# A change to a kernel

A Trainium2 kernel in raw Bass. Each change is traced through the code before it is run; then its result is given, and at the end why.

## The inputs

From the reference program:

~~~python
kernel_name = 'mk_macaron_d1_jaxref_r8_a5b7fc'
~~~

The reference program's inputs, by name, type and shape:

~~~text
L0_attn_x: float32 [1, 1024, 256]
L0_attn_Wq: float32 [256, 256]
L0_attn_Wk: float32 [256, 256]
L0_attn_Wv: float32 [256, 256]
L0_attn_Wo: float32 [256, 256]
L0_attn_norm_w: float32 [256]
L0_ffn_gate_w: float32 [16, 256]
L0_ffn_sgate_w: float32 [1, 256]
L0_ffn_w13: float32 [16, 352, 256]
L0_ffn_w2: float32 [16, 256, 176]
L0_ffn_shared_gate_up_w: float32 [1408, 256]
L0_ffn_shared_down_w: float32 [256, 704]
~~~

## The kernel

This version passes the check below. Parts that the changes do not touch are left out, as marked.

~~~python
from contextlib import ExitStack
import numpy as np
import concourse.bass as bass
from concourse import mybir
F32 = mybir.dt.float32
I32 = mybir.dt.int32
ALU = mybir.AluOpType
ACT = mybir.ActivationFunctionType
AX = mybir.AxisListType
P = 128
N = 1024
D = 256
KD = D // P
NT = N // P
HALF = 512
NE, TOPK = 16, 4
FE, FS = 176, 704
KE = FE // 2
NC = NE + 1
CH = 64
NH = 2
LN_EPS, RMS_EPS = 1e-5, 1e-6
# ... lines 23 to 29 stand in the diff
UNITS = 2 * NJ
C_ID, C_TRI, C_LE, C_SE, C_ST, C_SLOT, C_TILE = 0, 128, 384, 512, 640, 768, 768 + TL
C_ALL = C_TILE + TL
I_TOK, I_DUMP = 0, NT
I_ALL = NT + TL
def spread(a, axis, n):
    a = a.unsqueeze(axis)
    shape = list(a.shape)
    shape[axis] = n
    return a.broadcast_to(shape)
def macaron(nc, x, w13, w2, wsh1, wsh2, wgate, wkqv, woT, normw, consts, iconsts, out):
    ctx = ExitStack()
    def sb(name, shape, dt=F32):
        return ctx.enter_context(nc.sbuf_tensor(name, shape, dt))
    def sem(name):
        return ctx.enter_context(nc.semaphore(name))
    with ctx:
        ps = ctx.enter_context(nc.psum_tensor("ps", [P, 8, HALF], F32))
        slots_dram = nc.dram_tensor("slots", [SLOTS, ROW], F32, kind="Internal").ap()
        sums_dram = [[nc.dram_tensor(f"sums{f}_{a}", [N + P, D], F32, kind="Internal").ap() for a in range(NA)]
# ... lines 50 to 52 left out
        X = sb("X", [P, NT, D])
        XR = sb("XR", [P, NT, ROW])
        XT = sb("XT", [P, KD, N])
# ... lines 56 to 59 left out
        WG = sb("WG", [P, KD, NC])
        WA = sb("WA", [P, KD, 3 * D])
        WO = sb("WO", [P, NH, D])
        nw = sb("nw", [P, NH])
        eps_ln = sb("eps_ln", [P, 1])
        eps_rms = sb("eps_rms", [P, 1])
        one = sb("one", [P, 1])
        ones = sb("ones", [P, P])
        zeros = sb("zeros", [P, ROW])
        warm = sb("warm", [P, HALF], mybir.dt.bfloat16)
        st6 = sb("st6", [P, NT, 6])
        mv = sb("mv", [P, NT, 2])
        lnv = sb("lnv", [P, NT])
        rstd = sb("rstd", [P, NT])
# ... lines 74 to 102 left out
        xt = [area(2048 + h * D, D) for h in range(2)]
        sg = [area(2560 + h * FE, FE) for h in range(2)]
        hm = [area(2560 + (2 + h) * FE, FE) for h in range(2)]
        ht = [ar[0:KE, 3264 + h * D:3264 + (h + 1) * D] for h in range(2)]
        xs_all = sb("xs", [P, NX * ROW])
# ... lines 108 to 115 stand in the diff
        E1 = sb("E1", [P, NH, N])
        V = back
        steps = sb("steps", [P, D])
# ... lines 119 to 126 stand in the diff
        rl = sb("rl", [P, NT])
        rr = sb("rr", [P, NT])
        ident = cst[:, C_ID:C_ID + P]
        tri2 = cst[:, C_TRI:C_TRI + NH * P].bitcast(I32)
# ... lines 131 to 137 left out
        s_x = [sem(f"s_x{q}") for q in range(4)]
        s_cst, s_wg, s_ws, s_we, s_wa, s_fill, s_zero, s_out = (
            sem(n) for n in "s_cst s_wg s_ws s_we s_wa s_fill s_zero s_out".split())
        s_set, s_ids = sem("s_set"), sem("s_ids")
        s_mv, s_ln, s_rs, s_xn, s_tp, s_xc = (sem(n) for n in "s_mv s_ln s_rs s_xn s_tp s_xc".split())
        s_lg, s_lgc, s_ex, s_sgx, s_sel, s_rank, s_pos, s_disp, s_tab, s_chain = (
            sem(n) for n in "s_lg s_lgc s_ex s_sgx s_sel s_rank s_pos s_disp s_tab s_chain".split())
        s_ug, s_uu, s_usi, s_uh, s_u2, s_xsh = (sem(n) for n in "s_ug s_uu s_usi s_uh s_u2 s_xsh".split())
        s_xs = [sem(f"s_xs{i}") for i in range(NX)]
        s_tx, s_xtc, s_l1, s_sil, s_hm, s_ht, s_htc, s_l2, s_y = (
            sem(n) for n in "s_tx s_xtc s_l1 s_sil s_hm s_ht s_htc s_l2 s_y".split())
# ... lines 149 to 156 stand in the diff
        block = ctx.enter_context(nc.Block())
        def wait(eng, s, v):
            if v > 0:
                eng.wait_ge(s, v)
        def half(h):
            return slice(h * HALF, (h + 1) * HALF)
        def tok(t):
            return slice(t * P, (t + 1) * P)
# ... lines 165 to 175 stand in the diff
            return len(range(a, TL, NA))
        @block.sync
        def _(sp):
            for q in range(4):
                sp.dma_start(X[:, 2 * q:2 * q + 2, :], x[:, 2 * q:2 * q + 2, :]).then_inc(s_x[q], 16)
            sp.dma_start(cst[:, :], consts).then_inc(s_cst, 16)
            sp.dma_start(ics[:, :], iconsts).then_inc(s_cst, 16)
            sp.dma_start(WG[:, :, :], wgate).then_inc(s_wg, 16)
            sp.dma_start(WS1[:, :, :, :], wsh1).then_inc(s_ws, 16)
            sp.dma_start(WS2[:, :, :], wsh2).then_inc(s_ws, 16)
            sp.wait_ge(s_set, 1)
            sp.dma_start(slots_dram.rearrange("(t p) n -> p t n", p=P), spread(zeros[:, :], 1, TL)).then_inc(s_fill, 16)
            for e in range(0, NE, 4):
                sp.dma_start(W13[:, e:e + 4, :, :], w13[:, e:e + 4, :, :]).then_inc(s_we, 16)
# ... lines 190 to 196 stand in the diff
            sp.dma_start(nw[:, :], normw).then_inc(s_wa, 16)
            for f in range(2):
                sp.wait_ge(s_disp, 16 * NT * TOPK * (f + 1))
                for i in range(TL):
                    wait(sp, s_hm, TL * f + i - NX + 1)
# ... lines 202 to 211 stand in the diff
            sp.wait_ge(s_out, 16 * NT)
        @block.tensor
        def _(pe):
            def keep_warm(n, bank):
                for _ in range(n):
# ... lines 217 to 223 stand in the diff
            def logits(f, t):
                pe.wait_ge(s_xc, NT * 2 * f + t + 1)
                for k in range(KD):
                    mm = pe.matmul(ps[:, 2, t * NC:(t + 1) * NC], XT[:, k, tok(t)], WG[:, k, :], start=k == 0, stop=k == KD - 1)
                if t == NT - 1:
                    mm.then_inc(s_lg, 1)
            def ranks(f):
                pe.wait_ge(s_sel, f + 1)
                pe.matmul(ps[:, 3, 0:NT * NE], ones[:, :], upto[:, :, :].rearrange("p e t -> p t e"), start=True, stop=False)
                pe.matmul(ps[:, 3, 0:NT * NE], minus_later, gt[:, :, :].rearrange("p t e -> p (t e)"), start=False, stop=True)
                pe.matmul(ps[:, 3, NT * NE:NT * NE + NE], ones[:, :], upto[:, :, NT - 1], start=True, stop=True).then_inc(s_rank, 1)
            def unit_in(f, u):
# ... lines 236 to 238 left out
                wait(pe, s_uh, UNITS * f + u - 1)
                last = j == NJ - 1
                for k in range(KD):
                    mm = pe.matmul(ps[:, 4 + u % 2, :], WS1[:, k, 2 * (NJ - 1) if last else j, :], XT[:, k, half(h)],
                                   start=k == 0, stop=k == KD - 1)
                mm.then_inc(s_ug, 1)
                if not last:
                    for k in range(KD):
                        mm = pe.matmul(ps[:, 6 + u % 2, :], WS1[:, k, NJ - 1 + j, :], XT[:, k, half(h)],
                                       start=k == 0, stop=k == KD - 1)
                    mm.then_inc(s_uu, 1)
            def unit_out(f, u):
# ... lines 251 to 257 left out
                rows = slice(0, LAST if j == NJ - 1 else P)
                for i in range(4):
                    mm = pe.matmul(ps[:, 2 * h + i // 2, i % 2 * D:(i % 2 + 1) * D], Hs[u % 2][rows, tok(i)], WS2[rows, j, :],
                                   start=j == 0 and i % 2 == 0, stop=j == NJ - 1, skip_group_check=True)
                mm.then_inc(s_u2, 1)
            def slot_turn(f, i):
# ... lines 264 to 267 left out
                for k in range(KD):
                    mm = pe.transpose(ps[:, i % 2, k * P:(k + 1) * P], xs[i % NX][:, k * P:(k + 1) * P], ident)
                mm.then_inc(s_tx, 1)
            def slot_in(f, i, e):
# ... lines 272 to 278 left out
                for k in range(KD):
                    w = W13[:, bass.ds(e, 1), k, :].rearrange("p a n -> p (a n)")
                    mm = pe.matmul(ps[:, 4 + i % 2, 0:2 * FE], xt[i % 2][:, k * P:(k + 1) * P], w, start=k == 0, stop=k == KD - 1)
                mm.then_inc(s_l1, 1)
            def slot_hidden(f, i):
                pe.wait_ge(s_hm, TL * f + i + 1)
                wait(pe, s_htc, TL * f + i - 1)
                for c in range(2):
                    mm = pe.transpose(ps[0:KE, 6 + i % 2, c * P:(c + 1) * P], hm[i % 2][:, c * KE:(c + 1) * KE], ident)
                mm.then_inc(s_ht, 1)
            def slot_out(f, i, e):
                if i < 2:
                    pe.wait_ge(s_xsh, NT * (f + 1))
                wait(pe, s_y, TL * f + i - 1)
                pe.wait_ge(s_htc, TL * f + i + 1)
                for c in range(2):
                    w = W2[:, bass.ds(e, 1), c, :].rearrange("p a n -> p (a n)")
                    mm = pe.matmul(ps[:, 2 + i % 2, 0:D], ht[i % 2][:, c * P:(c + 1) * P], w, start=c == 0, stop=c == 1)
                mm.then_inc(s_l2, 1)
            def expert(i):
# ... lines 299 to 312 stand in the diff
                unit_out(f, 0)
                for u in range(2, UNITS):
                    unit_in(f, u)
                    unit_out(f, u - 1)
# ... lines 317 to 332 left out
            def attention():
                pe.wait_ge(s_wa, 48)
                for t in range(NT):
                    turned(1, t)
                def project(h, e, cols, bank, done):
                    for k in range(KD):
                        mm = pe.matmul(ps[:, bank + 2 * h + e, :], WA[:, k, cols + e * P:cols + (e + 1) * P], XT[:, k, half(h)],
                                       start=k == 0, stop=k == KD - 1)
                    mm.then_inc(done, 1)
                for cols, bank, done in ((0, 0, a_kp), (D, 4, a_qp)):
                    for h in range(2):
                        pe.wait_ge(s_xc, NT + (4 * h + 4 if cols == 0 else NT))
# ... lines 345 to 415 stand in the diff
            attention()
            ffn(1)
# ... lines 418 to 442 stand in the diff
                sgate = ps[:, 2, 0:NT * NC].rearrange("p (t c) -> p t c", c=NC)[:, :, NE]
                act.activation(sgt[:, :], sgate, ACT.Exp, scale=-1.0).then_inc(s_sgx, 1)
            def unit(f, u):
                act.wait_ge(s_ug, UNITS * f + u + 1)
                wait(act, s_uh, UNITS * f + u - 1)
                rows = slice(0, LAST if u % NJ == NJ - 1 else P)
                act.activation(Sg[u % 2][rows, :], ps[rows, 4 + u % 2, :], ACT.Silu).then_inc(s_usi, 1)
            def slots(f):
                def turned(i):
                    act.wait_ge(s_tx, TL * f + i + 1)
                    wait(act, s_l1, TL * f + i - 1)
                    act.activation(xt[i % 2], ps[:, i % 2, 0:D], ACT.Copy).then_inc(s_xtc, 1)
                def silu(i):
                    act.wait_ge(s_l1, TL * f + i + 1)
                    wait(act, s_hm, TL * f + i - 1)
                    act.activation(sg[i % 2], ps[:, 4 + i % 2, 0:FE], ACT.Silu).then_inc(s_sil, 1)
                turned(0)
                for i in range(TL):
                    silu(i)
# ... lines 462 to 468 stand in the diff
                slots(f)
# ... lines 470 to 503 stand in the diff
                    wait(act, f_y, t - 3)
                    out_t = ps[:, t % 2, 0:NH * P].rearrange("p (h n) -> p h n", h=NH)
# ... lines 506 to 539 stand in the diff
            act.preload_act_table_set("natural_log_exp_and_others")
            attention()
            ffn(1)
        @block.gpsimd
        def _(pool):
            def dispatch(f):
# ... lines 546 to 548 left out
                for t in range(NT):
                    for r in range(TOPK):
                        pool.indirect_dma_start(
                            out=slots_dram[:, :], out_offset=bass.IndirectOffsetOnAxis(ap=pos[:, t, r:r + 1], axis=0),
                            in_=XR[:, t, :], in_offset=None).then_inc(s_disp, 16)
            def gather_sums(f):
                pool.wait_ge(s_zero, 32 * NA)
                for i in range(TL):
                    a = i % NA
                    pool.wait_ge(s_y, TL * f + i + 1)
                    wait(pool, s_sum[a], 16 * (turns_of(a) * f + i // NA))
                    pool.indirect_dma_start(
                        out=sums_dram[f][a][:, :], out_offset=bass.IndirectOffsetOnAxis(ap=idx[:, i:i + 1], axis=0),
                        in_=ys[i % NY], in_offset=None, compute_op=ALU.add).then_inc(s_sum[a], 16)
            pool.memset(steps[:, :], 1.0).then_inc(a_steps, 1)
            pool.wait_ge(a_steps, 1)
            pool.memset(steps[:, :].rearrange("p (c n) -> p c n", n=CH)[:, :, 0], 0.0).then_inc(a_steps, 1)
# ... lines 566 to 587 stand in the diff
            dispatch(1)
            gather_sums(1)
        @block.vector
        def _(dve):
            chain = [0]
            def link(ins):
                chain[0] += 1
                ins.then_inc(s_chain, 1)
# ... lines 596 to 625 stand in the diff
                    dve.wait_ge(s_uu, ups(f, u))
                wait(dve, s_u2, UNITS * f + u - 1)
                if u % NJ < NJ - 1:
                    ins = dve.tensor_tensor(Hs[u % 2], ps[:, 6 + u % 2, :], Sg[u % 2], ALU.mult)
                else:
                    ins = dve.tensor_tensor(Hs[u % 2][0:LAST, :], ps[LAST:P, 4 + u % 2, :], Sg[u % 2][0:LAST, :], ALU.mult)
                ins.then_inc(s_uh, 1)
            def shared_sums(f, h):
                dve.wait_ge(s_u2, UNITS * f + NJ * (h + 1))
                for i in range(4):
                    t = 4 * h + i
                    dve.scalar_tensor_tensor(X[:, t, :], ps[:, 2 * h + i // 2, i % 2 * D:(i % 2 + 1) * D], gate[:, t:t + 1],
                                             X[:, t, :], ALU.mult, ALU.add).then_inc(s_xsh, 1)
            def choose(f):
                dve.wait_ge(s_lg, f + 1)
                logit = ps[:, 2, 0:NT * NC].rearrange("p (t c) -> p t c", c=NC)[:, :, 0:NE]
                link(dve.tensor_reduce(t1[:, :], logit, AX.X, ALU.max))
                dve.tensor_tensor(lg[:, :, :], logit, experts(t1[:, :]), ALU.subtract).then_inc(s_lgc, 1)
                dve.wait_ge(s_ex, f + 1)
                link(dve.tensor_reduce(t1[:, :], ex[:, :, :], AX.X, ALU.add))
                link(dve.reciprocal(t2[:, :], t1[:, :]))
                link(dve.tensor_tensor(pr[:, :, :], ex[:, :, :], experts(t2[:, :]), ALU.mult))
# ... lines 648 to 696 left out
            def slots(f):
# ... lines 698 to 700 left out
                def hidden(i, e):
# ... lines 702 to 705 left out
                    wait(dve, s_ht, TL * f + i - 1)
                    dve.scalar_tensor_tensor(hm[i % 2], ps[:, 4 + i % 2, FE:2 * FE], row[:, bass.ds(e + R_CF, 1)], sg[i % 2],
                                             ALU.mult, ALU.mult).then_inc(s_hm, 1)
                def turned(i):
                    dve.wait_ge(s_ht, TL * f + i + 1)
                    wait(dve, s_l2, TL * f + i - 1)
                    dve.tensor_copy(ht[i % 2], ps[0:KE, 6 + i % 2, 0:D]).then_inc(s_htc, 1)
                def result(i):
                    dve.wait_ge(s_l2, TL * f + i + 1)
                    if i >= NY:
                        a = (i - NY) % NA
                        dve.wait_ge(s_sum[a], 16 * (turns_of(a) * f + (i - NY) // NA + 1))
                    dve.tensor_copy(ys[i % NY], ps[:, 2 + i % 2, 0:D]).then_inc(s_y, 1)
                dve.wait_ge(s_tab, f + 1)
                e = expert(0)
                for i in range(TL):
                    hidden(i, e)
                    if i + 1 < TL:
                        e = expert(i + 1)
                    if i > 0:
# ... lines 726 to 740 stand in the diff
                unit(f, 0)
                unit(f, 1)
                tables(f)
                for u in range(2, NJ + 1):
                    unit(f, u)
                shared_sums(f, 0)
                for u in range(NJ + 1, UNITS):
# ... lines 748 to 755 stand in the diff
                    dve.tensor_tensor(Q[:, e, half(h)], ps[:, 4 + i, :], Q[:, e, half(h)], ALU.mult).then_inc(a_q, 1)
                for k in range(NH):
                    ins = dve.tensor_scalar(WO[:, k, :], WO[:, k, :], nw[:, k:k + 1], None, ALU.mult)
# ... lines 759 to 815 stand in the diff
            dve.memset(eps_ln[:, :], LN_EPS)
            dve.memset(eps_rms[:, :], RMS_EPS)
            dve.memset(one[:, :], 1.0).then_inc(s_set, 1)
# ... lines 819 to 832 stand in the diff
        return np.ascontiguousarray(w.reshape(-1, P, w.shape[1]).transpose(1, 0, 2))
    w13, w2 = a["L0_ffn_w13"], a["L0_ffn_w2"]
    sgu, sd = a["L0_ffn_shared_gate_up_w"], a["L0_ffn_shared_down_w"]
    whole = (NJ - 1) * P
    blocks = np.concatenate([sgu[:whole], sgu[FS:FS + whole], sgu[whole:FS], sgu[FS + whole:]])
# ... lines 838 to 844 stand in the diff
    c[:, C_TRI + P:C_TRI + 2 * P] = tri
    c[:, C_LE:C_LE + P] = -(s >= t).astype(np.float32)
    c[:, C_SE:C_SE + P] = t % NE != 0
    c[:, C_ST:C_ST + P] = t % NT != 0
    c[:, C_SLOT:C_SLOT + TL] = np.arange(TL) * P + s
    c[:, C_TILE:C_TILE + TL] = np.arange(TL)
    ic = np.zeros((P, I_ALL), np.int32)
    ic[:, I_TOK:I_TOK + NT] = np.arange(NT) * P + s
    ic[:, I_DUMP:I_DUMP + TL] = N + s
    return {
        "x": tiles(a["L0_attn_x"][0]),
        "w13": np.ascontiguousarray(w13.reshape(NE, 2 * FE, KD, P).transpose(3, 0, 2, 1)),
        "w2": np.ascontiguousarray(w2.reshape(NE, D, 2, KE).transpose(3, 0, 2, 1)),
        "wsh1": np.ascontiguousarray(wsh1),
        "wsh2": np.ascontiguousarray(wsh2),
        "wgate": tiles(np.concatenate([a["L0_ffn_gate_w"], a["L0_ffn_sgate_w"]]).T),
        "wkqv": tiles(np.concatenate([a["L0_attn_Wk"], a["L0_attn_Wq"], a["L0_attn_Wv"]]).T),
        "woT": tiles(a["L0_attn_Wo"].T),
        "normw": np.ascontiguousarray(a["L0_attn_norm_w"].reshape(NH, P).T),
# ... lines 864 to 876 left out
~~~

## The check

Each version is built for the chip and then run in the instruction-level simulator with its race detector on. The run must end, and the outputs must be finite and agree with the reference within bounds. A version can fail by a data race, a semaphore race, a deadlock, NaN or inf, wrong values, a read of memory that it has not written, or a refusal by the build. The simulator fills memory that was never written with NaN and refuses most reads of bytes that still belong to an earlier tile.

## Change 1, to the kernel above

~~~diff
--- before.py
+++ after.py
@@ -23,7 +23,7 @@
 TL = (TOPK * N + NE * (P - 1)) // P
 SLOTS = TL * P
 R_CF, R_ID, ROW = D, D + NE, D + NE + 4
-NA = 3
+NA = 2
 NX, NY = 3, 4
 NJ = 6
 LAST = FS - (NJ - 1) * P
@@ -108,8 +108,7 @@
         xs = [xs_all[:, i * ROW:(i + 1) * ROW] for i in range(NX)]
         ys = [area(3776 + i * D, D) for i in range(NY)]
         back = sb("back", [P, NT, D])
-        acb = [back[:, i * NA:(i + 1) * NA, :] for i in range(2)]
-        tmp = [back[:, 2 * NA + i, :] for i in range(2)]
+        acb = [back[:, i * 2 * NA:(i + 1) * 2 * NA, :].rearrange("p (a t) n -> p a t n", a=NA) for i in range(2)]
         A = area(0, 2 * N).rearrange("p (h n) -> p h n", h=NH)
         K = area(2 * N, 2 * N).rearrange("p (h n) -> p h n", h=NH)
         Q = area(4 * N, 2 * N).rearrange("p (h n) -> p h n", h=NH)
@@ -119,8 +118,12 @@
         Kg = [sb(f"Kg{p}", [P, NH, P]) for p in range(2)]
         Qd = [sb(f"Qd{p}", [P, NH, P]) for p in range(4)]
         Kt = [sb(f"Kt{p}", [P, D]) for p in range(2)]
-        U = [xs_all[:, i * D:(i + 1) * D].rearrange("p (h n) -> p h n", h=NH) for i in range(3)]
-        ST = [sb(f"ST{i}", [P, NH, P]) for i in range(6)]
+        U = [xs_all[:, i * D:(i + 1) * D].rearrange("p (h n) -> p h n", h=NH) for i in range(2)]
+        ST = [sb(f"ST{i}", [P, NH, P]) for i in range(3)]
+        lf = sb("lf", [P, NH, NT])
+        ls = sb("ls", [P, NH, NT])
+        lm = sb("lm", [P, NH, NT])
+        G = sb("G", [P, NH, NT])
         SM = [sb(f"SM{p}", [P, NH * P]) for p in range(3)]
         OT = [sb(f"OT{p}", [P, NH, P]) for p in range(4)]
         Os = [cmp[:, p * 16:(p + 1) * 16, :].rearrange("p t e -> p (t e)").rearrange("p (h n) -> p h n", h=NH) for p in range(2)]
@@ -149,8 +152,8 @@
         s_sum = [sem(f"s_sum{a}") for a in range(NA)]
         s_acb = [sem(f"s_acb{i}") for i in range(2)]
         s_tmp, s_xu = sem("s_tmp"), sem("s_xu")
-        a_kp, a_qp, a_sk, a_sq, a_q, a_wo = (sem("a_" + n) for n in "kp qp sk sq q wo".split())
-        a_steps, a_g, a_L, a_f, a_A, a_e = (sem("a_" + n) for n in "steps g L f A e".split())
+        a_kp, a_qp, a_sk, a_s2, a_sq, a_q, a_wo = (sem("a_" + n) for n in "kp qp sk s2 sq q wo".split())
+        a_steps, a_L, a_K, a_A, a_e = (sem("a_" + n) for n in "steps L K A e".split())
         a_vp, a_v, a_kg, a_qk, a_c, a_kt, a_sc, a_kv, a_sm, a_u, a_st, a_o, a_ow = (
             sem("a_" + n) for n in "vp v kg qk c kt sc kv sm u st o ow".split())
         f_sq, f_y, f_ln, f_r = (sem("f_" + n) for n in "sq y ln r".split())
@@ -165,11 +168,10 @@
         def quarter(q):
             return slice(q * D, (q + 1) * D)
         def t_bank(c, t):
-            return (6 if c == 1 else 0) + t % 2
-        def kv_bank(c):
-            return ps[:, 6 + c, 0:NH * P].rearrange("p (h n) -> p h n", h=NH)
-        def chunk_end(h, g):
-            return E1[:, h, (g + 1) * CH - 1:(g + 1) * CH]
+            return (t % 2, 6 + t % 2, 3)[c]
+        B_KT, B_SC, B_KV, B_Y = 4, 5, 6, 7
+        def rates_to(c, t):
+            return NT // 2 * c + (t // 2 + 1 if c < 2 else t + 1)
         def ups(f, u):
             return (NJ - 1) * (2 * f + u // NJ) + min(u % NJ + 1, NJ - 1)
         def turns_of(a):
@@ -190,7 +192,7 @@
             sp.dma_start(W2[:, :, :, :], w2).then_inc(s_we, 16)
             for f in range(2):
                 for a in range(NA):
-                    sp.dma_start(sums_dram[f][a].rearrange("(t p) n -> p t n", p=P),
+                    sp.dma_start(sums_dram[f][a][:, :].rearrange("(t p) n -> p t n", p=P),
                                  spread(zeros[:, 0:D], 1, NT + 1)).then_inc(s_zero, 16)
             sp.dma_start(WA[:, :, :], wkqv).then_inc(s_wa, 16)
             sp.dma_start(WO[:, :, :], woT).then_inc(s_wa, 16)
@@ -202,10 +204,11 @@
                     sp.dma_start(xs[i % NX], slots_dram[tok(i), :]).then_inc(s_xs[i % NX], 16)
                 for a in range(NA):
                     sp.wait_ge(s_sum[a], 16 * turns_of(a) * (f + 1))
-                for t in range(NT):
-                    wait(sp, s_tmp, NT * f + t - 1)
+                for q in range(NT // 2):
+                    wait(sp, s_xu, NT * 2 * f + 2 * q - 2 if q >= 2 else 0)
                     for a in range(NA):
-                        sp.dma_start(acb[t % 2][:, a, :], sums_dram[f][a][tok(t), :]).then_inc(s_acb[t % 2], 16)
+                        rows = sums_dram[f][a][2 * q * P:(2 * q + 2) * P, :].rearrange("(t p) n -> p t n", p=P)
+                        sp.dma_start(acb[q % 2][:, a, :, :], rows).then_inc(s_acb[q % 2], 16)
             for t in range(NT):
                 sp.wait_ge(s_xu, 2 * NT + t + 1)
                 sp.dma_start(out[tok(t), :], X[:, t, :]).then_inc(s_out, 16)
@@ -217,7 +220,7 @@
                     pe.matmul(ps[:, bank, :], warm[:, 0:P], warm[:, :], start=True, stop=True)
             def turned(c, t):
                 pe.wait_ge(s_xn, NT * c + t + 1)
-                wait(pe, s_xc, NT * c + t - 1)
+                wait(pe, s_xc, NT * c + t - (1 if c < 2 else 0))
                 for k in range(KD):
                     mm = pe.transpose(ps[:, t_bank(c, t), k * P:(k + 1) * P], XR[:, t, k * P:(k + 1) * P], ident)
                 mm.then_inc(s_tp, 1)
@@ -299,14 +302,14 @@
                 return nc.values_load(tab[0:1, i:i + 1], engines=[mybir.EngineType.PE], min_val=0, max_val=NE - 1,
                                       skip_runtime_bounds_check_because="a count of tiles, held at the last expert's number")
             def ffn(f):
-                for t in range(NT + 1):
-                    if t < NT:
-                        if f == 0 and t == 0:
-                            pe.wait_ge(s_cst, 32)
-                            pe.wait_ge(s_wg, 16)
-                        turned(2 * f, t)
-                    if t > 0:
-                        logits(f, t - 1)
+                if f == 0:
+                    pe.wait_ge(s_cst, 32)
+                    pe.wait_ge(s_wg, 16)
+                    for t in range(NT + 1):
+                        if t < NT:
+                            turned(0, t)
+                        if t > 0:
+                            logits(0, t - 1)
                 unit_in(f, 0)
                 unit_in(f, 1)
                 ranks(f)
@@ -345,71 +348,72 @@
                         for e in range(NH):
                             project(h, e, cols, bank, done)
                 for t in range(NT):
-                    pe.wait_ge(a_sk, t // 2 + 1)
                     for k in range(KD):
                         mm = pe.matmul(ps[:, t // 2, t % 2 * D:(t % 2 + 1) * D], XT[:, k, tok(t)], WA[:, k, 2 * D:3 * D],
                                        start=k == 0, stop=k == KD - 1)
                     if t % 2 == 1:
                         mm.then_inc(a_vp, 1)
                 pe.wait_ge(a_q, 4)
-                keep_warm(8, 4)
-                pe.wait_ge(a_v, NT // 2)
-                def turn_k(t, p):
+                keep_warm(8, B_KT)
+                def turn_k(t):
                     pe.wait_ge(a_kg, t + 1)
                     wait(pe, a_kt, t)
                     for h in range(NH):
-                        mm = pe.transpose(ps[:, 3, h * P:(h + 1) * P], Kg[p][:, h, :], ident)
+                        mm = pe.transpose(ps[:, B_KT, h * P:(h + 1) * P], Kg[t % 2][:, h, :], ident)
                     mm.then_inc(a_c, 1)
-                def scores(t, p):
+                def scores(t):
                     pe.wait_ge(a_qk, t + 1)
                     wait(pe, a_sm, t)
                     for h in range(NH):
-                        mm = pe.matmul(ps[:, 2, h * P:(h + 1) * P], Kg[p][:, h, :], Qd[t % 4][:, h, :], start=True, stop=True)
+                        mm = pe.matmul(ps[:, B_SC, h * P:(h + 1) * P], Kg[t % 2][:, h, :], Qd[t % 4][:, h, :], start=True, stop=True)
                     mm.then_inc(a_sc, 1)
-                def kv(t, p):
+                def kv(t):
                     pe.wait_ge(a_kt, t + 1)
-                    wait(pe, a_u, 2 * t)
+                    pe.wait_ge(a_v, t // 2 + 1)
+                    wait(pe, a_u, t)
                     for h in range(NH):
-                        for c in range(2):
-                            r = slice(c * CH, (c + 1) * CH)
-                            mm = pe.matmul(kv_bank(c)[:, h, :], Kt[p][r, h * P:(h + 1) * P], V[r, t, h * P:(h + 1) * P],
-                                           start=True, stop=True)
+                        mm = pe.matmul(ps[:, B_KV, h * P:(h + 1) * P], Kt[t % 2][:, h * P:(h + 1) * P], V[:, t, h * P:(h + 1) * P],
+                                       start=True, stop=True)
                     mm.then_inc(a_kv, 1)
                 def outputs(t):
                     pe.wait_ge(a_sm, t + 1)
                     wait(pe, a_ow, t - 1)
-                    pe.wait_ge(a_st, 2 * t + 1)
+                    pe.wait_ge(a_v, max(t // 2, t % 2) + 1)
+                    wait(pe, a_st, t)
                     for h in range(NH):
                         to = ps[:, t % 2, h * P:(h + 1) * P]
-                        mm = pe.matmul(to, V[:, t, h * P:(h + 1) * P], SM[t % 3][:, h * P:(h + 1) * P],
-                                       start=True, stop=False, skip_group_check=True)
-                        for c in range(2):
-                            g = 2 * t + c
-                            if g > 0:
-                                mm = pe.matmul(to[:, c * CH:(c + 1) * CH], ST[g % 6][:, h, :], Qd[t % 4][:, h, c * CH:(c + 1) * CH],
-                                               start=False, stop=c == 1, skip_group_check=True)
+                        mm = pe.matmul(to, V[:, t, h * P:(h + 1) * P], SM[t % 3][:, h * P:(h + 1) * P], start=True, stop=t == 0)
+                        if t > 0:
+                            mm = pe.matmul(to, ST[t % 3][:, h, :], Qd[t % 4][:, h, :], start=False, stop=True)
                     mm.then_inc(a_o, 1)
                 def product(t):
                     if t == 0:
                         pe.wait_ge(a_wo, 1)
                     pe.wait_ge(a_ow, t + 1)
+                    wait(pe, s_xu, NT + t if t > 0 else 0)
+                    for k in range(NH):
+                        pe.matmul(ps[:, B_Y, 0:D], OT[t % 4][:, k, :], WO[:, k, :], start=k == 0, stop=k == NH - 1)
                     pe.wait_ge(f_sq, t + 1)
-                    wait(pe, s_xu, NT + t - 1)
                     for k in range(NH):
-                        pe.matmul(ps[:, 4 + t % 2, 0:D], OT[t % 4][:, k, :], WO[:, k, :], start=k == 0, stop=k == NH - 1)
-                    for k in range(NH):
-                        mm = pe.matmul(ps[:, 4 + t % 2, D:D + 1], Os[t % 2][:, k, :], ones[:, 0:1], start=k == 0, stop=k == NH - 1)
+                        mm = pe.matmul(ps[:, B_Y, D:D + 1], Os[t % 2][:, k, :], ones[:, 0:1], start=k == 0, stop=k == NH - 1)
                     mm.then_inc(f_y, 1)
-                for t in range(NT + 3):
-                    if t < NT:
-                        turn_k(t, t % 2)
-                        scores(t, t % 2)
-                    if 1 <= t <= NT:
-                        kv(t - 1, (t - 1) % 2)
-                    if 2 <= t < NT + 2:
-                        outputs(t - 2)
-                    if t >= 3:
-                        product(t - 3)
+                for i in range(NT + 6):
+                    if i < NT:
+                        turn_k(i)
+                    if 1 <= i < NT:
+                        kv(i - 1)
+                    if i < NT:
+                        scores(i)
+                    if 1 <= i <= NT:
+                        outputs(i - 1)
+                    if 2 <= i < NT + 2:
+                        product(i - 2)
+                    if i == 5:
+                        pe.wait_ge(a_v, NT // 2)
+                    if 5 <= i < NT + 5:
+                        turned(2, i - 5)
+                    if i >= 6:
+                        logits(1, i - 6)
             pe.wait_ge(s_set, 1)
             keep_warm(6, 3)
             ffn(0)
@@ -418,25 +422,25 @@
         @block.scalar
         def _(act):
             chain = [0]
+            def rates(c, t, n):
+                some = slice(t, t + n)
+                act.wait_ge(s_mv, NT * c + t + n)
+                act.activation(lnv[:, some], mv[:, some, 1], ACT.Ln, bias=eps_ln[:, :]).then_inc(s_ln, 1)
+                act.wait_ge(s_ln, rates_to(c, t))
+                act.activation(rstd[:, some], lnv[:, some], ACT.Exp, scale=-0.5).then_inc(s_rs, 1)
+            def copied(c, t):
+                act.wait_ge(s_tp, NT * c + t + 1)
+                src = ps[:, t_bank(c, t), 0:D].rearrange("p (k n) -> p k n", k=KD)
+                act.activation(XT[:, :, tok(t)], src, ACT.Copy).then_inc(s_xc, 1)
             def norm(c):
-                def rates(q):
-                    two = slice(2 * q, 2 * q + 2)
-                    act.wait_ge(s_mv, NT * c + 2 * q + 2)
-                    act.activation(lnv[:, two], mv[:, two, 1], ACT.Ln, bias=eps_ln[:, :]).then_inc(s_ln, 1)
-                    act.wait_ge(s_ln, NT // 2 * c + q + 1)
-                    act.activation(rstd[:, two], lnv[:, two], ACT.Exp, scale=-0.5).then_inc(s_rs, 1)
-                def copied(t):
-                    act.wait_ge(s_tp, NT * c + t + 1)
-                    src = ps[:, t_bank(c, t), 0:D].rearrange("p (k n) -> p k n", k=KD)
-                    act.activation(XT[:, :, tok(t)], src, ACT.Copy).then_inc(s_xc, 1)
-                rates(0)
-                rates(1)
+                rates(c, 0, 2)
+                rates(c, 2, 2)
                 for q in range(2, 4):
-                    copied(2 * q - 4)
-                    copied(2 * q - 3)
-                    rates(q)
+                    copied(c, 2 * q - 4)
+                    copied(c, 2 * q - 3)
+                    rates(c, 2 * q, 2)
                 for t in range(4, NT):
-                    copied(t)
+                    copied(c, t)
             def router(f):
                 act.wait_ge(s_lgc, f + 1)
                 act.activation(ex[:, :, :], lg[:, :, :], ACT.Exp).then_inc(s_ex, 1)
@@ -462,7 +466,8 @@
                     if i + 1 < TL:
                         turned(i + 1)
             def ffn(f):
-                norm(2 * f)
+                if f == 0:
+                    norm(0)
                 router(f)
                 for u in range(UNITS):
                     unit(f, u)
@@ -470,34 +475,39 @@
             def attention():
                 norm(1)
                 act.preload_act_table(ACT.Sigmoid)
-                for to, bank, done, out_done in ((A, 0, a_kp, a_sk), (Q, 4, a_qp, a_sq)):
-                    for h in range(2):
-                        for e in range(NH):
-                            act.wait_ge(done, 2 * h + e + 1)
-                            act.activation(to[:, e, half(h)], ps[:, bank + 2 * h + e, :], ACT.Sigmoid).then_inc(out_done, 1)
+                for i in range(5):
+                    if i < 4:
+                        h, e = i // 2, i % 2
+                        act.wait_ge(a_kp, i + 1)
+                        act.activation(A[:, e, half(h)], ps[:, i, :], ACT.Sigmoid).then_inc(a_sk, 1)
+                    if i > 0:
+                        h, e = (i - 1) // 2, (i - 1) % 2
+                        act.wait_ge(a_sk, i)
+                        act.activation(E1[:, e, half(h)], A[:, e, half(h)], ACT.Sigmoid).then_inc(a_s2, 1)
+                for i in range(4):
+                    h, e = i // 2, i % 2
+                    act.wait_ge(a_qp, i + 1)
+                    act.activation(Q[:, e, half(h)], ps[:, 4 + i, :], ACT.Sigmoid).then_inc(a_sq, 1)
                 act.preload_act_table_set("natural_log_exp_and_others")
                 def logs(q):
-                    g = A[:, :, quarter(q)]
-                    act.wait_ge(a_sk, 4)
-                    act.activation(g, g, ACT.Exp, scale=-1.0).then_inc(a_g, 1)
-                    act.wait_ge(a_g, q + 1)
-                    act.activation(g, g, ACT.Ln, bias=one[:, :]).then_inc(a_L, 1)
-                    act.wait_ge(a_L, q + 1)
-                    act.activation(K[:, :, quarter(q)], g, ACT.Exp, scale=-1.0).then_inc(a_f, 1)
+                    act.wait_ge(a_s2, 4 if q > 1 else 2)
+                    act.activation(A[:, :, quarter(q)], E1[:, :, quarter(q)], ACT.Ln).then_inc(a_L, 1)
                 def decays(q):
                     act.wait_ge(a_A, q + 1)
                     a = A[:, :, quarter(q)]
-                    act.activation(E1[:, :, quarter(q)], a, ACT.Exp, scale=-1.0)
-                    act.activation(a, a, ACT.Exp).then_inc(a_e, 1)
-                def turned(t, p):
+                    some = slice(max(2 * q, 1), 2 * q + 2)
+                    act.activation(E1[:, :, quarter(q)], a, ACT.Exp)
+                    act.activation(G[:, :, some], lm[:, :, some], ACT.Exp)
+                    act.activation(a, a, ACT.Exp, scale=-1.0).then_inc(a_e, 1)
+                def keys(t):
                     act.wait_ge(a_c, t + 1)
                     wait(act, a_kv, t - 1)
-                    act.activation(Kt[p][:, :], ps[:, 3, 0:D], ACT.Copy).then_inc(a_kt, 1)
-                def states(g):
-                    act.wait_ge(a_u, g)
-                    wait(act, a_o, (g - 6) // 2 + 1)
+                    act.activation(Kt[t % 2][:, :], ps[:, B_KT, 0:D], ACT.Copy).then_inc(a_kt, 1)
+                def state(t):
+                    act.wait_ge(a_u, t)
+                    wait(act, a_o, t - 2)
                     for h in range(NH):
-                        ins = act.activation(ST[g % 6][:, h, :], U[(g - 1) % 3][:, h, :], ACT.Copy, scale=chunk_end(h, g - 1))
+                        ins = act.activation(ST[t % 3][:, h, :], U[(t - 1) % 2][:, h, :], ACT.Copy, scale=G[:, h, t:t + 1])
                     ins.then_inc(a_st, 1)
                 def outputs(t):
                     act.wait_ge(a_o, t + 1)
@@ -506,34 +516,34 @@
                     act.activation(OT[t % 4][:, :, :], out_t, ACT.Copy).then_inc(a_ow, 1)
                 def rms(t):
                     act.wait_ge(f_y, t + 1)
-                    act.activation(rl[:, t:t + 1], ps[:, 4 + t % 2, D:D + 1], ACT.Ln, bias=eps_rms[:, :], scale=1.0 / D).then_inc(f_ln, 1)
+                    act.activation(rl[:, t:t + 1], ps[:, B_Y, D:D + 1], ACT.Ln, bias=eps_rms[:, :], scale=1.0 / D).then_inc(f_ln, 1)
                     act.wait_ge(f_ln, t + 1)
                     act.activation(rr[:, t:t + 1], rl[:, t:t + 1], ACT.Exp, scale=-0.5).then_inc(f_r, 1)
-                def step(t):
-                    if t < NT:
-                        turned(t, t % 2)
-                    if 1 <= t <= NT:
-                        states(2 * t - 1)
-                        if t < NT:
-                            states(2 * t)
-                    if 2 <= t < NT + 2:
-                        outputs(t - 2)
-                    if t >= 4:
-                        rms(t - 4)
+                def step(i):
+                    if i < NT:
+                        keys(i)
+                    if 4 <= i < NT + 4:
+                        rates(2, i - 4, 1)
+                    if 1 <= i < NT:
+                        state(i)
+                    if 1 <= i <= NT:
+                        outputs(i - 1)
+                    if 5 <= i < NT + 5:
+                        copied(2, i - 5)
+                    if 2 <= i < NT + 2:
+                        rms(i - 2)
                 logs(0)
+                logs(1)
                 decays(0)
-                logs(1)
+                logs(2)
+                logs(3)
+                decays(1)
                 step(0)
-                decays(1)
+                decays(2)
                 step(1)
-                logs(2)
-                step(2)
-                decays(2)
-                logs(3)
-                step(3)
                 decays(3)
-                for t in range(4, NT + 4):
-                    step(t)
+                for i in range(2, NT + 5):
+                    step(i)
             act.preload_act_table_set("natural_log_exp_and_others")
             act.wait_ge(s_set, 1)
             ffn(0)
@@ -566,22 +576,23 @@
             def attention():
                 def grown(t):
                     pool.wait_ge(a_e, t // 2 + 1)
+                    pool.wait_ge(a_K, t // 4 + 1)
                     wait(pool, a_sc, t - 1)
                     pool.tensor_tensor(Kg[t % 2][:, :, :], K[:, :, tok(t)], A[:, :, tok(t)], ALU.mult).then_inc(a_kg, 1)
                 def decayed(t):
+                    pool.wait_ge(a_q, 2 * (t // 4) + 2)
                     wait(pool, a_o, t - 3)
                     pool.tensor_tensor(Qd[t % 4][:, :, :], Q[:, :, tok(t)], E1[:, :, tok(t)], ALU.mult).then_inc(a_qk, 1)
                 def squares(t):
                     pool.wait_ge(a_ow, t + 1)
                     wait(pool, f_y, t - 1)
                     pool.tensor_tensor(Os[t % 2], OT[t % 4][:, :, :], OT[t % 4][:, :, :], ALU.mult).then_inc(f_sq, 1)
-                pool.wait_ge(a_q, 4)
-                for t in range(NT + 3):
-                    if t < NT:
-                        grown(t)
-                        decayed(t)
-                    if t >= 3:
-                        squares(t - 3)
+                for i in range(NT + 2):
+                    if i < NT:
+                        grown(i)
+                        decayed(i)
+                    if i >= 2:
+                        squares(i - 2)
             dispatch(0)
             gather_sums(0)
             attention()
@@ -596,30 +607,26 @@
                 dve.wait_ge(s_chain, chain[0])
             def experts(a):
                 return spread(a, 2, NE)
-            def norm(c):
-                def stats(t):
-                    if c == 0:
-                        dve.wait_ge(s_x[t // 2], 16)
-                    else:
-                        dve.wait_ge(s_xu, NT * (c - 1) + t + 1)
-                    link(dve.bn_stats(st6[:, t, :], X[:, t, :]))
-                    dve.bn_aggr(mv[:, t, :], st6[:, t, :]).then_inc(s_mv, 1)
-                def scale(t):
-                    dve.wait_ge(s_rs, NT // 2 * c + t // 2 + 1)
-                    dve.wait_ge(s_mv, NT * c + t + 1)
-                    dve.tensor_scalar(XR[:, t, 0:D], X[:, t, :], mv[:, t, 0:1], rstd[:, t:t + 1], ALU.subtract, ALU.mult).then_inc(s_xn, 1)
-                return stats, scale
-            def norm_all(c):
-                stats, scale = norm(c)
-                for t in range(4):
-                    stats(t)
-                for q in range(2, 4):
-                    scale(2 * q - 4)
-                    scale(2 * q - 3)
-                    stats(2 * q)
-                    stats(2 * q + 1)
-                for t in range(4, NT):
-                    scale(t)
+            def stats(c, t):
+                if c == 0:
+                    dve.wait_ge(s_x[t // 2], 16)
+                else:
+                    dve.wait_ge(s_xu, NT * (c - 1) + t + 1)
+                link(dve.bn_stats(st6[:, t, :], X[:, t, :]))
+                dve.bn_aggr(mv[:, t, :], st6[:, t, :]).then_inc(s_mv, 1)
+            def scale(c, t):
+                dve.wait_ge(s_rs, rates_to(c, t))
+                dve.wait_ge(s_mv, NT * c + t + 1)
+                dve.tensor_scalar(XR[:, t, 0:D], X[:, t, :], mv[:, t, 0:1], rstd[:, t:t + 1], ALU.subtract, ALU.mult).then_inc(s_xn, 1)
+            def norm(c, added):
+                for t in range(NT):
+                    added(t)
+                    stats(c, t)
+                    if t >= 3 and t % 2 == 1:
+                        scale(c, t - 3)
+                        scale(c, t - 2)
+                scale(c, NT - 2)
+                scale(c, NT - 1)
             def unit(f, u):
                 dve.wait_ge(s_usi, UNITS * f + u + 1)
                 if u % NJ < NJ - 1:
@@ -726,15 +733,13 @@
                         result(i - 1)
                     turned(i)
                 result(TL - 1)
-            def combine(f):
-                for t in range(NT):
-                    dve.wait_ge(s_acb[t % 2], 16 * NA * (NT // 2 * f + t // 2 + 1))
-                    wait(dve, s_xu, 2 * NT * f + t - 1)
-                    dve.tensor_tensor(tmp[t % 2], acb[t % 2][:, 0, :], acb[t % 2][:, 1, :], ALU.add)
-                    dve.wait_ge(s_xsh, NT * f + t + 1)
-                    dve.tensor_tensor(X[:, t, :], X[:, t, :], acb[t % 2][:, 2, :], ALU.add).then_inc(s_tmp, 1)
-                    dve.wait_ge(s_tmp, NT * f + t + 1)
-                    dve.tensor_tensor(X[:, t, :], X[:, t, :], tmp[t % 2], ALU.add).then_inc(s_xu, 1)
+            def combine(f, t):
+                q = t // 2
+                dve.wait_ge(s_acb[q % 2], 16 * NA * (NT // 4 * f + q // 2 + 1))
+                dve.wait_ge(s_xsh, NT * f + t + 1)
+                dve.tensor_tensor(X[:, t, :], X[:, t, :], acb[q % 2][:, 0, t % 2, :], ALU.add).then_inc(s_tmp, 1)
+                dve.wait_ge(s_tmp, NT * f + t + 1)
+                dve.tensor_tensor(X[:, t, :], X[:, t, :], acb[q % 2][:, 1, t % 2, :], ALU.add).then_inc(s_xu, 1)
             def ffn(f):
                 choose(f)
                 places(f)
@@ -748,8 +753,10 @@
                     unit(f, u)
                 shared_sums(f, 1)
                 slots(f)
-                combine(f)
             def attention():
+                for h in range(2):
+                    dve.wait_ge(a_s2, 2 * h + 2)
+                    dve.tensor_scalar(K[:, :, half(h)], E1[:, :, half(h)], -1.0, 1.0, ALU.mult, ALU.add).then_inc(a_K, 1)
                 for i in range(4):
                     h, e = i // 2, i % 2
                     dve.wait_ge(a_sq, i + 1)
@@ -759,57 +766,55 @@
                 ins.then_inc(a_wo, 1)
                 dve.wait_ge(a_steps, 2)
                 def sums(q):
-                    dve.wait_ge(a_f, q + 1)
-                    f = K[:, :, quarter(q)]
-                    dve.tensor_scalar(f, f, -1.0, 1.0, ALU.mult, ALU.add)
+                    dve.wait_ge(a_L, q + 1)
                     for h in range(NH):
                         a = A[:, h, quarter(q)]
                         ins = dve.tensor_tensor_scan(a, steps[:, :], a, 0.0, ALU.mult, ALU.add)
-                    ins.then_inc(a_A, 1)
+                    link(ins)
+                    a = A[:, :, quarter(q)].rearrange("p h (t n) -> p h t n", n=P)
+                    two = slice(2 * q, 2 * q + 2)
+                    dve.tensor_copy(ls[:, :, two], a[:, :, :, P - 1])
+                    link(dve.tensor_copy(lf[:, :, two], a[:, :, :, CH - 1]))
+                    dve.tensor_tensor(a[:, :, :, 0:CH], a[:, :, :, 0:CH], spread(lf[:, :, two], 3, CH), ALU.subtract)
+                    some = slice(max(2 * q, 1), 2 * q + 2)
+                    past = slice(max(2 * q, 1) - 1, 2 * q + 1)
+                    dve.tensor_tensor(lm[:, :, some], ls[:, :, past], lf[:, :, some], ALU.add).then_inc(a_A, 1)
                 def values(b):
                     dve.wait_ge(a_vp, b + 1)
                     dve.tensor_copy(V[:, 2 * b:2 * b + 2, :], ps[:, b, :].rearrange("p (t n) -> p t n", n=D)).then_inc(a_v, 1)
                 def masked(t):
                     dve.wait_ge(a_sc, t + 1)
                     wait(dve, a_o, t - 2)
-                    dve.copy_predicated(SM[t % 3][:, :], tri2, ps[:, 2, 0:NH * P]).then_inc(a_sm, 1)
-                def sums_to(g):
-                    if g % 2 == 0:
-                        dve.wait_ge(a_kv, g // 2 + 1)
-                    wait(dve, a_st, g - 2)
-                    kv = kv_bank(g % 2)
-                    if g == 0:
+                    dve.copy_predicated(SM[t % 3][:, :], tri2, ps[:, B_SC, 0:NH * P]).then_inc(a_sm, 1)
+                def summed(t):
+                    dve.wait_ge(a_kv, t + 1)
+                    wait(dve, a_st, t - 1)
+                    kv = ps[:, B_KV, 0:NH * P].rearrange("p (h n) -> p h n", h=NH)
+                    if t == 0:
                         dve.tensor_copy(U[0], kv).then_inc(a_u, 1)
-                        return
-                    dve.wait_ge(a_u, g)
-                    for h in range(NH):
-                        ins = dve.scalar_tensor_tensor(U[g % 3][:, h, :], U[(g - 1) % 3][:, h, :], chunk_end(h, g - 1), kv[:, h, :],
-                                                       ALU.mult, ALU.add)
-                    ins.then_inc(a_u, 1)
+                    else:
+                        dve.wait_ge(a_u, t)
+                        for h in range(NH):
+                            ins = dve.scalar_tensor_tensor(U[t % 2][:, h, :], U[(t - 1) % 2][:, h, :], G[:, h, t:t + 1], kv[:, h, :],
+                                                           ALU.mult, ALU.add)
+                        ins.then_inc(a_u, 1)
                 def added(t):
                     dve.wait_ge(f_r, t + 1)
-                    dve.scalar_tensor_tensor(X[:, t, :], ps[:, 4 + t % 2, 0:D], rr[:, t:t + 1], X[:, t, :],
+                    dve.scalar_tensor_tensor(X[:, t, :], ps[:, B_Y, 0:D], rr[:, t:t + 1], X[:, t, :],
                                              ALU.mult, ALU.add).then_inc(s_xu, 1)
-                def step(t):
-                    if t < NT:
-                        masked(t)
-                    if 1 <= t <= NT:
-                        sums_to(2 * t - 2)
-                        if t < NT:
-                            sums_to(2 * t - 1)
-                    if t >= 4:
-                        added(t - 4)
-                sums(0)
-                for b in range(4):
-                    values(b)
-                sums(1)
-                step(0)
-                step(1)
-                sums(2)
-                step(2)
-                sums(3)
-                for t in range(3, NT + 4):
-                    step(t)
+                for q in range(4):
+                    sums(q)
+                    values(q)
+                for i in range(NT + 4):
+                    if i < NT:
+                        masked(i)
+                    if 1 <= i < NT:
+                        summed(i - 1)
+                    if 3 <= i < NT + 3:
+                        added(i - 3)
+                        stats(2, i - 3)
+                    if i >= 4:
+                        scale(2, i - 4)
             dve.memset(zeros[:, :], 0.0)
             dve.memset(warm[:, :], 0.0)
             dve.memset(ones[:, :], 1.0)
@@ -819,14 +824,15 @@
             for a in range(3):
                 dve.memset(SM[a][:, :], 0.0)
             dve.memset(XR[:, :, R_ID:ROW], 0.0)
-            norm_all(0)
+            norm(0, lambda t: None)
             dve.wait_ge(s_cst, 32)
             dve.tensor_copy(XR[:, :, R_ID:R_ID + 1].bitcast(I32), token_no.unsqueeze(2)).then_inc(s_ids, 1)
             ffn(0)
-            norm_all(1)
+            norm(1, lambda t: combine(0, t))
             attention()
-            norm_all(2)
             ffn(1)
+            for t in range(NT):
+                combine(1, t)
 def layout(inputs):
     a = {k: np.asarray(v) for k, v in inputs.items()}
     def tiles(w):
@@ -838,7 +844,7 @@
     wsh1 = blocks.reshape(2 * NJ - 1, P, KD, P).transpose(3, 2, 0, 1)
     wsh2 = np.concatenate([sd.T, np.zeros((NJ * P - FS, D), sd.dtype)]).reshape(NJ, P, D).transpose(1, 0, 2)
     s, t = np.arange(P)[:, None], np.arange(P)[None, :]
-    tri = ((s // CH == t // CH) & (s <= t)).astype(np.float32)
+    tri = (s <= t).astype(np.float32)
     c = np.zeros((P, C_ALL), np.float32)
     c[:, C_ID:C_ID + P] = np.eye(P)
     c[:, C_TRI:C_TRI + P] = tri
~~~

### Trace

1. Hunks in order.
 - `NA` goes 3 to 2 (sums_dram, s_sum, s_acb counts). `acb` becomes two [P,2,2,D] views of `back`; `tmp` goes.
 - `U` shrinks to 2, `ST` to 3; `lf, ls, lm, G` are new.
 - Semaphores: a_s2 and a_K appear; a_g and a_f go.
 - `t_bank` is now t%2, 6+t%2 or 3; B_KT, B_SC, B_KV, B_Y are 4, 5, 6, 7.
 - SP loads pairs of tiles.
 - PE: the third norm moves into attention, the `a_sk` wait before the V projection goes, kv becomes whole-tile, outputs and product are re-timed.
 - ACT: double sigmoid into E1, logs, decays, G, a new step order.
 - Pool: a_K and a_q waits enter grown and decayed.
 - DVE: combine is interleaved with norm(1), K comes from E1, `sums` is rebuilt, stats and scale of norm 2 sit inside attention.
 - `tri` becomes plain causal.

2. SP pair loads. `acb` uses 2*2*2 = 8 slices of `back`, which has NT = 8, so it fits. For f=0: q=0,1 load freely; q=2 waits s_xu >= 2 (tiles 0 and 1 combined, the readers of slot 0); q=3 waits 4. For f=1, q=2 waits 18, where s_xu stands at 16 before combine(1,0). The count 16*NA*(NT//4*f+q//2+1) is 32 for q=0, 64 for q=2, and 96 for f=1, q=0. Two DMAs per q give 32, and the next load of a slot waits on its consumption, so the increments cannot mix. V shares `back` with the f=1 loads. SP reaches those only after s_sum of the second ffn, whose slots depend on XR scaled inside attention and on PE work queued behind outputs(7). That reuse is ordered.

3. Combine into norm(1). combine(0,t) adds slice 0, increments s_tmp to t+1, waits, adds slice 1, and increments s_xu to t+1. `stats(1,t)` waits s_xu >= t+1. For t=3, scale(1,0) and scale(1,1) need s_rs >= rates_to(1,0) = 4+1 = 5. ACT's rates(1,0,2) needs s_mv >= 10, which stats(1,1) provides. After t=7 come scale 4,5, then 6,7. ACT's rates(1,6,2) sits after copied(1,2) and copied(1,3), whose scales were issued at t=5. No cycle arises.

4. Transposes of c=1 use banks 6 and 7. The earlier users there are the `hidden` transposes, read by DVE into ht before DVE starts norm(1); PE's s_xn wait carries that order. The Q projections into banks 6 and 7 wait s_xc >= 16, after every copied(1,t). Closed by `pe.wait_ge(s_xc, NT + ... NT)`.

5. K projection: bank + 2h + e gives banks 0, 1, 2, 3, each with an a_kp increment. PE then runs Q into 4, 5, 6, 7, and then V: t=0,1 into bank 0, t=2,3 into bank 1, t=6,7 into bank 3.
 The reader of bank 0 is `act.activation(A[:, e, half(h)], ps[:, i, :], ACT.Sigmoid).then_inc(a_sk, 1)`, with i=0. What holds V's first matmul, `ps[:, t // 2, ...]` with start=True, until that read is over?
 The deleted line was `pe.wait_ge(a_sk, t // 2 + 1)`. Nothing takes its place inside the `for t in range(NT)` loop.

6. Look for an indirect edge. After the K projections PE's only waits are s_xc >= 16, twice. Those increments come from `copied(1, t)`, all inside norm(1), and ACT issues norm(1) before `preload_act_table(ACT.Sigmoid)` and before any sigmoid. So s_xc = 16 says nothing about the reads of banks 0..3.
 The a_kp wait runs from PE to ACT, the wrong way. `pe.wait_ge(a_q, 4)` would imply the sigmoids, since a_q follows a_sq and ACT issues Q's sigmoids after K's, but it stands after the V loop. `project` holds no wait. a_v is waited on in kv and outputs, also later.
 Bank 0 at t=0, bank 1 at t=2, bank 2 at t=4 and bank 3 at t=6 are all written with no edge from ACT's read of the K projection. The four Q projections in between give time, not an order. The Trainium skill's PSUM page says accesses by two engines to one bank and quadrant must be guarded by a semaphore, and that the hardware does not arbitrate. This is an unordered write after read, and potentially a bank collision.

7. The reverse side: values(b) reads bank b after a_vp >= b+1, which is ordered behind PE, and does not help ACT's read.

8. E1 chain. ACT's second sigmoid waits a_sk >= i, and its a_s2 goes to DVE: K = 1 - E1 after a_s2 >= 2 and 4. decays(q) overwrites E1 only after a_A >= q+1, which DVE increments after both K operations in its FIFO. logs(0) waits a_s2 >= 2 (both e of half 0) and logs(2) waits 4. Ordered.

9. Algebra. `steps` is zero at each 64th column, so the scan restarts at column 64. ls is column 127 and lf column 63; subtracting lf from columns 0..63 refers the tile to its middle. G_t = exp(ls[t-1] + lf[t]) moves the state from one middle to the next. For q=0, `some` is 1:2 and `past` 0:1; for q=1, 2:4 and 1:3. G column 0 is never written, but U[0] is a copy and state starts at t=1, so it is never read. With f = sigmoid(sigmoid), ln f lies above -0.694, so 64 steps stay within 45 and exp stays finite.

10. Attention pipeline. At PE i=1: turn_k(1), kv(0), scores(1), outputs(0). ACT's step(1) state(1) waits a_u >= 1, from DVE summed(0) at i=1 after masked(1), whose scores(1) are already on PE's queue ahead of outputs(0). For a middle trip, product(3) at i=5 waits s_xu >= 11, added(2), which DVE issues at i=5 after masked(5); scores(5) precedes product(3) on PE. added(2) needs rms(2), in ACT step 4, behind rates(2,0), whose stats(2,0) comes at DVE i=3. At i=5 turned(2,0) waits s_xn >= 17, scale(2,0) at DVE i=4. Last, logits(1,7) at i=13 waits s_xc 24, ACT's copied(2,7) in step 12. No cycle.

11. Banks 4..7 after the Q phase: a_q >= 4 precedes keep_warm on bank 4. outputs use banks 0 and 1 after a_v >= max(t//2, t%2)+1, and `turned(2)` uses bank 3 after a_v >= 4. B_Y is rewritten only after s_xu >= NT+t, which follows f_r and thus rms's read. These hold.

12. Weighing: steps 2 to 4 and 8 to 11 give orders for the rebuilt parts, while steps 5 and 6 leave four PSUM banks rewritten by PE with nothing behind ACT's sigmoid reads. The missing edge exists on every schedule, though the values may come out right when ACT is quick. The forecast is a race report on ps bank 0, between the first V matmul and the K sigmoid; no earlier deadlock or refusal was found.

Verdict before the run: it fails with a data race (chance of passing: 10 in 100).

### Result

The version failed with a data race.

~~~text
PsumBankConflict: PSUM bank conflict (core 0): PE WRITE(ps) and the earlier Activation READ(ps) both use PSUM bank 0, partitions 0-31, and nothing orders them: the earlier instruction is Activation instruction #141 and engine PE is only synchronized with Activation instructions through #140.
Prior Instruction I-5392 : ACT Activation wait:S[a_kp]>=1 out=[dt.float32@ar_set:[[6144, 128], [1, 512]]] in=[dt.float32@ps_set:[[4096, 128], [1, 512]], 0, 1, 0] func=ActivationFunctionType.Sigmoid  update:S[a_sk]++1
Current Instruction I-2563 :  PE Matmult out=[dt.float32@ps_set:[[4096, 128], [1, 256]]] in=[dt.float32@WA_set+512:[[1536, 128], [1, 256]], dt.float32@XT_set:[[2048, 128], [1, 128]]] start_tensor_calc=True stop_tensor_calc=False tile_size=(128, 128) tile_position=(0, 0) 
  F
~~~

## Trying a fix

Steps 5 and 6 found it: the Matmult, `WA_set+512` at t=0, is the first V projection into bank 0; Activation #141 is the first K sigmoid, `S[a_sk]++1`. PE is synchronized only through #140. The deleted `a_sk` wait, counted per bank, supplies the missing edge for all four banks.

~~~diff
--- before.py
+++ after.py
@@ -349,4 +349,5 @@
                             project(h, e, cols, bank, done)
                 for t in range(NT):
+                    pe.wait_ge(a_sk, t // 2 + 1)
                     for k in range(KD):
                         mm = pe.matmul(ps[:, t // 2, t % 2 * D:(t % 2 + 1) * D], XT[:, k, tok(t)], WA[:, k, 2 * D:3 * D],
~~~

ACT's sigmoid i reads bank i and raises `a_sk` to i+1, so a wait for t//2+1 covers exactly the bank that tile t rewrites. Those sigmoids need only `a_kp` and earlier `a_sk` or `a_s2` work, and the Q projections are already queued, so no cycle appears. The new order of the attention loop was never reached by the failed run and could hide a second fault; the printed waits there appear sufficient, which leaves a modest risk. Chance of passing: 87 in 100.

The patched version passed the check.

The run confirms that the restored wait removes the reported conflict and that the rest of the change then passes, though the patched version was not run on a chip. The patch cures the fault. It puts the deleted line back unchanged, so the first V write into each bank again waits for the K sigmoid that reads that bank; the rest of the change stays.

## Why change 1 failed

The rule is in the message and in the Trainium skill's PSUM page: two engines on one bank and quadrant need a semaphore between them. Before the change, the `a_sk` wait in the V loop was that edge. That page says overlap raises an error and corrupts reads, so a run on the chip could give wrong data as well. Four Q projections come between, so whether the accesses meet there is not known.

The trace in hindsight. Steps 5 and 6 decided it: the deleted `a_sk` wait, then the search through `s_xc`, `a_kp`, `a_q` and `a_v` for another edge. The patched version passes, which settles, for the simulator, the doubts closed in steps 2 to 4 and 8 to 11: the paired loads, the interleaved norms, the decay algebra and the new attention order. The trace named no second fault, and none showed.

To carry over. When a wait is deleted in front of a PSUM access, find the earlier accesses by other engines, reads and writes alike, to the same bank and quadrant, and check that the remaining waits are met only after those accesses have ended.
